# A change to a kernel

A Trainium2 kernel in raw Bass. Each change is traced through the code before it is run; then its result is given, and at the end why.

## The inputs

From the reference program:

~~~python
kernel_name = 'mk_conv_attn_hybrid_d4_conv_nchw256_r4_712b72'
~~~

The reference program's inputs, by name, type and shape:

~~~text
x: float32 [32, 64, 16, 16]
L0_conv_W: float32 [64, 4]
L0_conv_b: float32 [64]
L1_conv_Wq: float32 [64, 64]
L1_conv_bq: float32 [64]
L1_conv_Wkv: float32 [128, 64]
L1_conv_bkv: float32 [128]
L1_conv_Wproj: float32 [64, 64]
L1_conv_bproj: float32 [64]
L1_conv_dwc_w: float32 [8, 1, 5, 5]
L1_conv_dwc_b: float32 [8]
L1_conv_scale_param: float32 [1, 1, 64]
L2_attn_fc_w: float32 [64, 64]
L2_attn_fc_b: float32 [64]
L2_attn_score_w: float32 [64]
L2_ffn_gate_w: float32 [64, 16]
L2_ffn_gate_b: float32 [16]
L2_ffn_w1: float32 [16, 64, 128]
L2_ffn_w2: float32 [16, 64, 128]
L2_ffn_w3: float32 [16, 128, 64]
L3_attn_qkv_w: float32 [64, 1024]
L3_attn_qkv_b: float32 [1024]
L3_attn_lunchbox: float32 [64, 32]
L3_attn_proj_w: float32 [512, 64]
L3_attn_proj_b: float32 [64]
L3_ffn_gate_w: float32 [64, 16]
L3_ffn_gate_b: float32 [16]
L3_ffn_w1: float32 [16, 64, 128]
L3_ffn_w2: float32 [16, 64, 128]
L3_ffn_w3: float32 [16, 128, 64]
~~~

## The kernel

This version passes the check below. Parts that the changes do not touch are left out, as marked.

~~~python
from contextlib import ExitStack
import numpy as np
import concourse.bass as bass
from concourse import mybir
F32 = mybir.dt.float32
F32R = mybir.dt.float32r
ALU = mybir.AluOpType
ACT = mybir.ActivationFunctionType
AX = mybir.AxisListType
B, C, HH, WW = 32, 64, 16, 16
N = HH * WW
P = 128
Q = B // 2
# ... lines 14 to 16 left out
E, HID = 16, 128
H3 = 8
# ... lines 19 to 24 left out
    def then(ins):
        n[0] += 1
        ins.then_inc(sem, 1)
        eng.wait_ge(sem, n[0])
    return then
def bcast(ap, shape):
    return ap.to_broadcast(shape)
def stage_norm(nc, sem, A, K, Xc, xn, wqkv, brow, wproj, rowk, epsv):
    with ExitStack() as st:
        def sb(name, shape, dt=F32):
            return st.enter_context(nc.sbuf_tensor(name, shape, dt))
        ps = st.enter_context(nc.psum_tensor("n_ps", [P, 8, BANK], F32))
# ... lines 37 to 59 left out
        with nc.Block() as block:
            @block.sync
            def _(sp):
                sp.dma_start(sp_[:, 0, :], A["L1_conv_scale_param"].rearrange("a b c -> (a b) c").to_broadcast([P, C])
# ... lines 64 to 67 left out
                for k, src in enumerate((A["L1_conv_bq"][0:C], A["L1_conv_bkv"][0:C], A["L1_conv_bkv"][C:2 * C])):
                    for b2 in range(2):
                        sp.dma_start(brow[0:1, k, b2, :], src.rearrange("(a c) -> a c", a=1)).then_inc(bias_in, 16)
                for name in ("fold", "iota", "fill", "reset", "upper"):
# ... lines 72 to 83 left out
            def _(act):
# ... lines 85 to 89 left out
                act.dma_start(K["ident"][:], A["k_ident"]).then_inc(big_w, 16)
                for half in range(2):
                    act.dma_start(w1[0:C, half, :], A["L1_conv_Wq"]).then_inc(big_w, 16)
                    act.dma_start(w1[C:P, half, :], A["L1_conv_Wkv"][0:C, :]).then_inc(big_w, 16)
                    act.dma_start(w2[0:C, half, :], A["L1_conv_Wkv"][C:2 * C, :]).then_inc(big_w, 16)
                    act.dma_start(w2[C:P, half, :], A["L1_conv_Wproj"]).then_inc(big_w, 16)
# ... lines 96 to 105 left out
            def _(pe):
# ... lines 107 to 111 left out
                pe.transpose(ps[:, 1, 0:P], w1[:].rearrange("p a c -> p (a c)"), K["ident"][:])
                pe.transpose(ps[:, 1, P:2 * P], w2[:].rearrange("p a c -> p (a c)"), K["ident"][:]).then_inc(wt_ready, 1)
# ... lines 114 to 120 left out
            def _(dve):
# ... lines 122 to 141 left out
                for g in range(G):
                    dve.wait_ge(x_in[g], 16)
                    xg = Xc[:, g * QG:(g + 1) * QG, :]
                    then(dve.tensor_tensor(xg, xg, ps[:, 0, 0:N].unsqueeze(1).to_broadcast([P, QG, N]), ALU.add))
# ... lines 146 to 167 left out
                dve.tensor_tensor(b4, b4, sp_[0:1, 7:8, :].to_broadcast([1, 4, C]), ALU.mult)
# ... lines 169 to 176 left out
def stage_qkv(nc, sem, A, K, xn, wqkv, brow, rowk, epsv, QKf, V, FM, S):
    with ExitStack() as st:
        def sb(name, shape, dt=F32):
            return st.enter_context(nc.sbuf_tensor(name, shape, dt))
        ps = st.enter_context(nc.psum_tensor("q_ps", [P, 8, BANK], F32))
# ... lines 182 to 189 left out
        mm, qk_ev, v_ev, ones = sem("q_mm"), sem("q_evac"), sem("q_vev"), sem("q_ones")
# ... lines 191 to 198 left out
        with nc.Block() as block:
            @block.sync
            def _(sp):
                sp.dma_start(sely[:], A["k_sely"]).then_inc(loaded, 16)
                sp.dma_start(dwb[:], A["L1_conv_dwc_b"].rearrange("(a d) -> a d", a=1).to_broadcast([P, HD])
                             ).then_inc(loaded, 16)
            @block.tensor
            def _(pe):
                for i in range(NT2):
                    if i >= 8 and i % 2 == 0:
                        pe.wait_ge(qk_ev, i // 2 - 3)
                    if i >= 8 and i % 4 == 0:
                        pe.wait_ge(v_ev, i // 4 - 1)
# ... lines 212 to 228 left out
                pe.wait_ge(v_ev, Q // 2)
# ... lines 230 to 239 left out
            def _(act):
# ... lines 241 to 265 left out
                for g in range(G):
                    for j in range(g * QG // 2, (g + 1) * QG // 2):
                        act.wait_ge(mm, 2 * j + 2)
                        act.copy(V[:, 2 * j:2 * j + 2, :, 0:2 * C],
                                 ps[:, 4 + j % 2, :].rearrange("p (q a c) -> p q a c", q=2, a=2)).then_inc(v_ev, 1)
# ... lines 271 to 288 left out
            def scale(eng, g, k0):
# ... lines 290 to 293 left out
                eng.tensor_tensor(v, v, f.unsqueeze(3).to_broadcast([P, 2 * QG, 2, C]), ALU.mult)
# ... lines 295 to 304 left out
            def _(dve):
                then = counter(dve, own_v)
                for g in range(G + 3):
                    if g < G:
                        for q in range(g * QG, (g + 1) * QG):
                            dve.wait_ge(mm, q + 1)
                            dve.scalar_tensor_tensor(out=rows(QK[:, q].rearrange("p a c -> p (a c)")), in0=rows(ps[:, q % 4, :]),
                                                     scalar=0.0, in1=epsv[:].unsqueeze(1).to_broadcast([P, 8, C]),
                                                     op0=ALU.max, op1=ALU.add).then_inc(qk_ev, 1)
                    if 0 <= g - 1 < G:
                        r = slice((g - 1) * QG * 8, g * QG * 8)
                        dve.wait_ge(squared, g)
                        dve.tensor_reduce(n2[:, r], rows(S[:, (g - 1) % 2]), AX.X, ALU.add).then_inc(norms, 1)
                        dve.wait_ge(sixth, g)
                        dve.tensor_reduce(n6[:, r], rows(S6[:, (g - 1) % 2]), AX.X, ALU.add).then_inc(norms, 1)
# ... lines 320 to 325 left out
def stage_attend(nc, sem, A, K, Xc, QKf, V, FM, wproj, X, WR, XD, zeros, zeroed):
    with ExitStack() as st:
        def sb(name, shape, dt=F32):
            return st.enter_context(nc.sbuf_tensor(name, shape, dt))
        ps = st.enter_context(nc.psum_tensor("a_ps", [P, 8, BANK], F32))
# ... lines 331 to 337 left out
        oT = sb("a_ot", [P, 2, 2, P])
# ... lines 339 to 341 left out
        nd_mm, y_ready, yf_ready, t_mm, o_ready, pr_mm, pr_ev = (
            sem("a_" + n) for n in ("nm", "yr", "yf", "tm", "or", "pm", "pe"))
        w_loaded, zeros_set = sem("a_wl"), sem("a_zs")
        with nc.Block() as block:
            @block.sync
            def _(sp):
                sp.dma_start(mask[:], A["k_mask"]).then_inc(loaded, 16)
                for b2 in range(2):
                    sp.dma_start(bp[:, b2, :], A["L1_conv_bproj"].rearrange("(a c) -> a c", a=1).to_broadcast([P, C])
                                 ).then_inc(loaded, 16)
                sp.wait_ge(zeros_set, 1)
                for part in range(PARTS):
                    rows = XD[part].rearrange("(p a b) c -> p a (b c)", p=P, b=4)
                    sp.dma_start(rows, zeros[:].unsqueeze(1).to_broadcast(rows.shape)).then_inc(zeroed, 16)
                load_weights(sp, A, "L2_ffn", WR, w_loaded)
            @block.tensor
            def _(pe):
                def kv(q):
                    if q >= 2:
                        pe.wait_ge(kv_ev, q - 1)
                    for par in range(2):
                        ins = pe.matmul(ps[:, 4 + q % 2, 0:2 * C + 1], QKf[:, q, par, 2 * C:4 * C],
                                        V[:, q, par, 0:2 * C + 1], start=(par == 0), stop=(par == 1))
                    ins.then_inc(kv_mm, 1)
                def qt(k):
                    if k >= 2:
                        pe.wait_ge(qt_ev, k - 1)
                    for u in range(4):
                        ins = pe.transpose(ps[:, 2 + k % 2, u * P:(u + 1) * P], QKf[:, 2 * k + u // 2, u % 2, 0:2 * C],
                                           K["ident"][:])
# ... lines 372 to 376 left out
                def numden(q):
# ... lines 378 to 381 left out
                    for par in range(2):
                        ins = pe.matmul(ps[:, q % 2, par * W:(par + 1) * W], QT[:, q, par, :], BD[:, q, :],
                                        start=True, stop=True)
                    ins.then_inc(nd_mm, 1)
                def turn(q):
                    if q == 0:
                        pe.wait_ge(qt_ev, Q // 2)
                    if q >= 2:
                        pe.wait_ge(o_ready, q - 1)
                    pe.wait_ge(yf_ready, q + 1)
                    for par in range(2):
                        ins = pe.transpose(ps[:, 2 + q % 2, par * P:(par + 1) * P], yf[:, q % 2, par], K["ident"][:])
                    ins.then_inc(t_mm, 1)
                def project(q):
                    if q >= 2:
                        pe.wait_ge(pr_ev, q - 1)
                    pe.wait_ge(o_ready, q + 1)
                    for par in range(2):
                        o = ps[:, 6 + q % 2, par * P:(par + 1) * P]
                        pe.matmul(o, Xc[:, q, par:N:2], K["ident"][:], start=True, stop=False)
                        ins = pe.matmul(o, oT[:, q % 2, par], wproj[:].rearrange("p b c -> p (b c)"),
                                        start=False, stop=True)
                    ins.then_inc(pr_mm, 1)
                for i in range(Q + 3):
                    if i < Q:
                        numden(i)
                    if 0 <= i - 2 < Q:
                        turn(i - 2)
                    if 0 <= i - 3 < Q:
                        project(i - 3)
            @block.scalar
            def _(act):
# ... lines 414 to 417 left out
                for q in range(Q):
                    act.wait_ge(t_mm, q + 1)
                    if q >= 2:
                        act.wait_ge(pr_mm, q - 1)
                    act.copy(oT[:, q % 2].rearrange("p a n -> p (a n)"), ps[:, 2 + q % 2, 0:2 * P]).then_inc(o_ready, 1)
            @block.gpsimd
            def _(pool):
                pool.memset(zeros[:], 0.0).then_inc(zeros_set, 1)
                for q in range(Q):
                    pool.wait_ge(y_ready, q + 1)
                    if q >= 2:
                        pool.wait_ge(t_mm, q - 1)
                    pool.tensor_tensor(yf[:, q % 2], y[:, q % 2], FM[:, q], ALU.add).then_inc(yf_ready, 1)
            @block.vector
            def _(dve):
                then = counter(dve, own_v)
                dve.wait_ge(loaded, 48)
                for q in range(Q):
                    dve.wait_ge(kv_mm, q + 1)
                    dve.tensor_tensor(BD[:, q, 0:P], ps[:, 4 + q % 2, 0:P], mask[:], ALU.mult)
                    dve.tensor_tensor(BD[:, q, P:W], mask[:, 0:P:HD], ps[:, 4 + q % 2, P:P + 1].to_broadcast([P, 2 * NH]),
                                      ALU.mult).then_inc(kv_ev, 1)
                def out(q):
                    dve.wait_ge(pr_mm, q + 1)
                    dve.tensor_tensor(X[:, q], ps[:, 6 + q % 2, 0:2 * P].rearrange("p (a n) -> p a n", a=2),
                                      bp[:].rearrange("p b c -> p (b c)").unsqueeze(1).to_broadcast([P, 2, P]),
                                      ALU.add).then_inc(pr_ev, 1)
                for q in range(Q):
# ... lines 446 to 451 left out
                    dve.tensor_tensor(y[:, q % 2].rearrange("p a (h d) -> p a h d", d=HD),
                                      nd[:, :, 0:P].rearrange("p a (h d) -> p a h d", d=HD),
                                      z[:, q % 2].unsqueeze(3).to_broadcast([P, 2, 2 * NH, HD]),
# ... lines 455 to 459 left out
class LayerNorm:
    def __init__(self, nc, sem, st, tag, X, out, done, room=None, sq=None):
        self.X, self.out, self.done = X, out, done
        self.xm = st.enter_context(nc.sbuf_tensor(tag + "xm", [P, Q, 2, 2 * C], F32))[:] if room is None else room
# ... lines 464 to 476 left out
    def pool(self, pool):
        for g in range(G):
            pool.wait_ge(self.mean_done, g + 1)
            pool.tensor_tensor(self.rows(self.xm, g), self.rows(self.X, g),
                               self.cols(self.mean, g).unsqueeze(2).to_broadcast([P, NT // G, C]),
                               ALU.add).then_inc(self.centered, 1)
    def center(self, dve, g):
        dve.wait_ge(self.mean_done, g + 1)
        dve.tensor_tensor(self.rows(self.xm, g), self.rows(self.X, g),
                          self.cols(self.mean, g).unsqueeze(2).to_broadcast([P, NT // G, C]),
# ... lines 487 to 501 left out
    def sum(self, dve, then, g):
        s = self.cols(self.mean, g)
        then(dve.tensor_reduce(s, self.rows(self.X, g), AX.X, ALU.add))
        dve.tensor_scalar(s, s, -1.0 / C, None, ALU.mult).then_inc(self.mean_done, 1)
    def variance(self, dve, then, g):
        s = self.cols(self.var, g)
        dve.wait_ge(self.squared, g + 1)
        then(dve.tensor_reduce(s, self.sq[:, g % 2].rearrange("p (r c) -> p r c", c=C), AX.X, ALU.add))
# ... lines 510 to 521 left out
    def part_vector(self, dve, then, part, more=lambda g: None):
        groups = (2 * part, 2 * part + 1)
        for step in (self.sum, lambda dve, then, g: self.center(dve, g), self.variance, self.normalize):
            for g in groups:
                step(dve, then, g)
# ... lines 527 to 536 left out
def load_weights(sp, A, L, WR, loaded):
    for k in range(2):
        for n, w in enumerate(("_w1", "_w2")):
# ... lines 540 to 543 left out
def plain_norm_out(ln_of, xn):
    def out(g):
        ln, k = ln_of(), NT // G
        return [(ln.rows(ln.xm if xn is None else xn, g), ln.rows(ln.xm, g), ln.r[:, g * k:(g + 1) * k].unsqueeze(2).to_broadcast([P, k, C]))]
    return out
def stage_pool(nc, sem, A, K, X):
    with ExitStack() as st:
        def sb(name, shape, dt=F32):
            return st.enter_context(nc.sbuf_tensor(name, shape, dt))
        ps = st.enter_context(nc.psum_tensor("p_ps", [P, 8, BANK], F32))
# ... lines 554 to 573 left out
        ln = LayerNorm(nc, sem, st, "p_", X, plain_norm_out(lambda: ln, H), normed)
        def by_batch(t, par):
            return t[:, :, par, :].rearrange("p q (b c) -> p c q b", b=2)
        with nc.Block() as block:
# ... lines 578 to 593 left out
            def _(pe):
                pe.wait_ge(loaded, 96)
                pe.transpose(ps[:, 7, 0:C], wf[:].rearrange("p a c -> p (a c)"), K["ident"][0:C, 0:C]).then_inc(w_mm, 1)
                for k in range(Q // 2):
# ... lines 598 to 600 left out
                    for u in range(4):
                        ins = pe.transpose(ps[:, k % 2, u * P:(u + 1) * P], H[:, 2 * k + u // 2, u % 2, :], K["ident"][:])
# ... lines 603 to 616 left out
            def _(act):
# ... lines 618 to 628 left out
                for par in range(2):
                    act.copy(AE[:, par].rearrange("p (c b) -> p c b", b=B),
                             co[:, par, 0:1, :].to_broadcast([P, C, B])).then_inc(spread, 1)
            @block.vector
            def _(dve):
# ... lines 634 to 645 left out
                for par in range(2):
                    ins = dve.tensor_tensor_scan(m[:, par, 1:B + 1], e[:, par], e[:, par], -3e38, ALU.max, ALU.max)
# ... lines 648 to 651 left out
                for par in range(2):
                    ins = dve.tensor_tensor_scan(s[:, par, 1:B + 1], ex[:, par, 0], ex[:, par, 1], 0.0,
# ... lines 654 to 659 left out
                for par in range(2):
                    cb = co[:, par, 1, :].rearrange("p (q b) -> p q b", b=2).unsqueeze(1).to_broadcast([P, C, Q, 2])
                    ins = dve.tensor_tensor(BH[:, par].rearrange("p (c q b) -> p c q b", q=Q, b=2),
                                            by_batch(H, par), cb, ALU.mult)
                then(ins)
                for par in range(2):
                    dve.wait_ge(spread, par + 1)
                    ins = dve.tensor_tensor_scan(BH[:, par], AE[:, par], BH[:, par], 0.0, ALU.mult, ALU.add)
                then(ins)
                for par in range(2):
                    dve.tensor_tensor(by_batch(X, par), by_batch(X, par),
                                      BH[:, par].rearrange("p (c q b) -> p c q b", q=Q, b=2), ALU.add)
BS = 256
PARTS = 2
TH = NT // PARTS
UNIT = 2
NU = -(-(2 * TH * P // BS + E - 1) // UNIT)
NBLK = NU * UNIT
WC = 2 * HID + C
class Mixture:
    def __init__(self, nc, sem, kept, A, K, X, L, WR, XD, YD, GY_last):
        def sb(name, shape, dt=F32):
            return kept.enter_context(nc.sbuf_tensor(L + name, shape, dt))
        self.nc, self.A, self.K, self.X, self.L, self.WR, self.XD, self.YD = nc, A, K, X, L, WR, XD, YD
        self.mx = sb("mx", [P, PARTS, 6, TH])
        self.slot = sb("slot", [P, PARTS, 2, TH], mybir.dt.int32)
        self.owner = sb("owner", [P, PARTS, NU, UNIT], mybir.dt.int32)
        self.gw, self.gb, self.gwr = sb("gw", [P, E]), sb("gb", [P, E]), sb("gwr", [P, 2, E], F32R)
# ... lines 688 to 694 left out
        self.counted, self.ranked, self.owned, self.slotted = sems("cn", "rk", "ow", "sl")
        self.scattered = sems(*(f"sc{h}" for h in range(PARTS)))
        self.gathered = sems(*(f"ga{j}" for j in range(PARTS * 4)))
        self.ln = LayerNorm(nc, sem, kept, L, X, plain_norm_out(lambda: self.ln, None), self.normed, room=0, sq=0)
    def routing_room(self, st, tag, parts, ps, xm=None, sq=None, **lent):
# ... lines 700 to 703 left out
        self.ps = ps
        self.ln.xm = sb("xm", [P, Q // PARTS, 2, 2 * C])[:] if xm is None else xm
        self.ln.sq = sb("sq", [P, 2, QG * 4 * C])[:] if sq is None else sq
        for part in parts:
            self.HL[part] = sb(f"hl{part}", [P, TH, 2, C])
        self.XS = sb("xs", [P, 4, 4 * P], F32R)
        self.lg, self.key, self.one1 = sb("lg", [P, TH, E]), sb("key", [P, TH, E]), sb("one1", [P, TH, E])
        self.tot, self.cum, self.off = sb("tot", [P, E, TH]), sb("cum", [P, E, TH]), sb("off", [P, E, TH])
        self.nbk = sb("nbk", [P, E, TH * P // BS])
        self.blk = sb("blk", [P, 4, E])
        self.own = sb("own", [P, NBLK, E])
        self.ownf = sb("ownf", [P, NBLK])
# ... lines 716 to 756 left out
    def load_gate(self, sp):
        for k in range(2):
            sp.dma_start(self.gw[k * C:(k + 1) * C, :], self.A[self.L + "_gate_w"]).then_inc(self.g_loaded, 16)
        sp.dma_start(self.gb[:], self.A[self.L + "_gate_b"].rearrange("(a c) -> a c", a=1).to_broadcast([P, E])
                     ).then_inc(self.g_loaded, 16)
    def sync(self, sp):
        for part in range(PARTS):
            def fetch(n, j, i):
                self.free(sp, self.w_lo, part, n, 4)
                owners = self.owner[0:1, part, bass.ds(n, 1)].rearrange("p n b -> p (n b)")
                _, experts = self.nc.values_load_multi_w_load_instructions(
                    owners, engines=[mybir.EngineType.SP], min_val=0, max_val=E - 1)
                for b in range(UNIT):
                    sp.dma_start(self.wb[:, j, b:b + 1], self.WR[:, bass.ds(experts[b], 1)]).then_inc(self.w_in[j], 16)
            sp.wait_ge(self.owned, part + 1)
# ... lines 772 to 790 left out
    def route_tensor(self, pe, part):
        ps, K = self.ps, self.K
        TG, KG = NT // G, NT // G // 4
        pe.wait_ge(self.gw_split, 2)
        for g in (2 * part, 2 * part + 1):
            pe.wait_ge(self.lo, g + 1)
            for k in range(g * KG, (g + 1) * KG):
                if k >= 2:
                    pe.wait_ge(self.tr_ev, k - 1)
                for u in range(4):
                    ins = pe.transpose(ps[:, k % 2, u * P:(u + 1) * P],
                                       self.HL[part][:, (4 * k + u) % TH].rearrange("p a c -> p (a c)"), K["ident"][:])
                ins.then_inc(self.tr_mm, 1)
            for t in range(g * TG, (g + 1) * TG):
                pe.wait_ge(self.tr_ev, t // 4 + 1)
                ins = pe.matmul(ps[:, 2 + t // TG, t % TG * 2 * E:(t % TG + 1) * 2 * E],
# ... lines 807 to 815 left out
    def tensor(self, pe):
        ps, K = self.ps, self.K
        for part in range(PARTS):
            def turn(n, j, i):
                self.free(pe, self.xt_out, part, n, 2)
                pe.wait_ge(self.x_in[j % 4], self.filled(part, j, i))
                for s in range(4):
                    ins = pe.transpose(ps[:, j % 2, s * P:(s + 1) * P], self.xb[:, j % 4, s], K["ident"][:])
                ins.then_inc(self.turned, 1)
# ... lines 825 to 839 left out
            def down(n, j):
                self.free(pe, self.y_out, part, n, 2)
                pe.wait_ge(self.h_lo, part * NU + n + 1)
                for s in range(4):
                    o = ps[:, 6 + j % 2, s * P:(s + 1) * P].rearrange("p (a c) -> p a c", a=2)
                    for k, h in enumerate((self.hh, self.hlo)):
# ... lines 846 to 848 left out
            def step(n, j, i):
                if not isinstance(n, int) or n + 3 < NU:
                    turn(n + 3, j + 3, i)
# ... lines 852 to 854 left out
            for n in range(3):
                turn(n, n, 0)
            for n in range(2):
                up(n, n)
            self.steps(pe, step)
    def route_scalar(self, act, part):
        ln, ps = self.ln, self.ps
# ... lines 862 to 875 left out
    def scalar(self, act):
        ps = self.ps
        for part in range(PARTS):
# ... lines 879 to 902 left out
            def step(n, j, i):
# ... lines 904 to 924 left out
            self.steps(act, step)
            store(NU - 1, (NU - 1) % 4)
    def split_gate(self, dve):
        dve.wait_ge(self.g_loaded, 48)
        dve.tensor_copy(self.gwr[:, 0], self.gw[:]).then_inc(self.gw_split, 1)
        dve.wait_ge(self.gw_split, 1)
        dve.tensor_tensor(self.gwr[:, 1], self.gw[:], self.gwr[:, 0].bitcast(F32), ALU.subtract
                          ).then_inc(self.gw_split, 1)
    def route_vector(self, dve, then, part):
        nc, ln, ps, K, mx = self.nc, self.ln, self.ps, self.K, self.mx
        full = [P, TH, E]
        lg, key, one1, blk = self.lg, self.key, self.one1, self.blk
        iota = K["iota"][:, 0:E].unsqueeze(1).to_broadcast(full)
        TG = NT // G
        def low(g):
            dve.wait_ge(self.hi, g + 1)
            hl = self.HL[part][:, g % 2 * TG:(g % 2 + 1) * TG]
            dve.tensor_tensor(hl[:, :, 1, :], ln.rows(ln.xm, g), hl[:, :, 0, :], ALU.subtract).then_inc(self.lo, 1)
        def by_tile(t):
            return t.rearrange("p e t -> p t e")
        ln.part_vector(dve, then, part, low)
        m = mx[:, part]
        def wide(k):
            return m[:, k].unsqueeze(2).to_broadcast(full)
        dve.wait_ge(self.lg_mm, (part + 1) * TH // 4)
        both = ps[:, 2 + 2 * part:4 + 2 * part, :].rearrange("p g (t a e) -> p g t a e", a=2, e=E)
        by_group = lg[:].rearrange("p (g t) e -> p g t e", g=2)
        then(dve.tensor_tensor(by_group, both[:, :, :, 0],
                               self.gb[:].unsqueeze(1).unsqueeze(1).to_broadcast([P, 2, TG, E]), ALU.add))
        then(dve.tensor_tensor(by_group, by_group, both[:, :, :, 1], ALU.add))
        for k, one in ((0, one1), (1, key)):
            then(dve.tensor_reduce(m[:, k], lg[:], AX.X, ALU.max))
            then(dve.tensor_tensor(key[:], lg[:], wide(k), ALU.is_equal))
            then(dve.scalar_tensor_tensor(out=key[:], in0=key[:], scalar=-64.0, in1=iota,
                                          op0=ALU.mult, op1=ALU.add))
            then(dve.tensor_reduce(m[:, 5], key[:], AX.X, ALU.min))
            if k == 1:
                dve.tensor_tensor(m[:, 2], m[:, 1], m[:, 0], ALU.subtract).then_inc(self.exp_in, 1)
            then(dve.tensor_tensor(one[:], key[:], wide(5), ALU.is_equal))
            if k == 0:
                then(dve.scalar_tensor_tensor(out=lg[:], in0=one1[:], scalar=-BIG, in1=lg[:],
                                              op0=ALU.mult, op1=ALU.add))
        dve.tensor_tensor(by_tile(self.tot[:]), one1[:], key[:], ALU.add).then_inc(self.counted, 1)
        dve.wait_ge(self.exp_out, part + 1)
        then(dve.tensor_scalar(m[:, 4], m[:, 3], 1.0, None, ALU.add))
        then(dve.reciprocal(m[:, 4], m[:, 4]))
        then(dve.tensor_tensor(m[:, 5], m[:, 3], m[:, 4], ALU.mult))
        dve.wait_ge(self.ranked, part + 1)
        flat = "p e t -> p (e t)"
        then(dve.tensor_copy(self.off[:].rearrange(flat), ps[:, 7, :]))
        then(dve.tensor_tensor_scan(self.cum[:].rearrange(flat), K["reset"][:], self.off[:].rearrange(flat), 0.0,
                                    ALU.mult, ALU.add))
        n_e = self.cum[:, :, TH - 1:TH]
        nb = self.nbk.shape[2]
        then(dve.tensor_tensor(self.nbk[:], n_e.to_broadcast([P, E, nb]),
                               K["fill"][:, 0:nb].unsqueeze(1).to_broadcast([P, E, nb]), ALU.is_gt))
        then(dve.tensor_reduce(blk[:, 0], self.nbk[:], AX.X, ALU.add))
# ... lines 982 to 993 stand in the diff
        for k, one in ((0, one1), (1, key)):
            then(dve.tensor_tensor(lg[:], one[:], by_tile(self.off[:]), ALU.mult))
# ... lines 996 to 1001 stand in the diff
            def weights(n, j):
                dve.wait_ge(self.w_hi, part * NU + n + 1)
                dve.tensor_tensor(self.wr[:, j % 4, 1], self.wb[:, j % 4], self.wr[:, j % 4, 0].bitcast(F32),
                                  ALU.subtract).then_inc(self.w_lo, 1)
            def product(n, j):
                dve.wait_ge(self.silu, part * NU + n + 1)
                dve.wait_ge(self.up2, part * NU + n + 1)
                self.free(dve, self.h_lo, part, n, 2)
                dve.tensor_tensor(self.hid[:, j % 2], self.gate[:, j % 2], ps[:, 4 + j % 2, :], ALU.mult
                                  ).then_inc(self.prod, 1)
            def rest(n, j):
                dve.wait_ge(self.h_hi, part * NU + n + 1)
                dve.tensor_tensor(self.hlo[:, j % 2], self.hid[:, j % 2], self.hh[:, j % 2].bitcast(F32),
                                  ALU.subtract).then_inc(self.h_lo, 1)
            def result(n, j, i):
                dve.wait_ge(self.down, part * NU + n + 1)
                if not isinstance(n, int) or n >= 4:
                    dve.wait_ge(self.stored[j % 4], self.filled(part, j, i) - 16)
                elif part:
                    dve.wait_ge(self.stored[j % 4], 16 * ((NU + 3 - j) // 4))
                y = ps[:, 6 + j % 2, :].rearrange("p (s a c) -> p s c a", s=4, a=2)
                dve.tensor_reduce(self.yb[:, j % 4].rearrange("p (s c) -> p s c", c=C), y, AX.X, ALU.add
                                  ).then_inc(self.y_out, 1)
            def step(n, j, i):
                peeled = isinstance(n, int)
                if peeled and n >= 1:
                    result(n - 1, (j + 3) % 4, (n - 1) // 4)
                if not peeled:
                    result(n - 1, (j + 3) % 4, i if j else i - 1)
                if not peeled or n + 3 < NU:
                    weights(n + 3, j + 3)
                if not peeled or n + 2 < NU:
                    product(n + 2, j + 2)
                if not peeled or n + 1 < NU:
                    rest(n + 1, j + 1)
            for n in range(3):
                weights(n, n)
            for n in range(2):
                product(n, n)
            rest(0, 0)
            self.steps(dve, step)
            result(NU - 1, (NU - 1) % 4, (NU - 1) // 4)
        for part in range(PARTS - 1):
            self.combine(dve, then, part)
    def combine(self, dve, then, part):
        for j in range(4):
            self.combine_quarter(dve, then, part, j)
    def combine_quarter(self, dve, then, part, j):
# ... lines 1050 to 1052 left out
        x = self.X[:].rearrange("p q a (b c) -> p (q a b) c", b=2)[:, t0:t0 + TQ]
        for k in range(2):
            y = self.GY[part][:, k, j * TQ:(j + 1) * TQ]
            share = self.mx[:, part, 4 + k, j * TQ:(j + 1) * TQ].unsqueeze(2).to_broadcast([P, TQ, C])
            then(dve.tensor_tensor(y, y, share, ALU.mult))
            then(dve.tensor_tensor(x, x, y, ALU.add))
def stage_mixture(nc, sem, mix, first, ready):
    with ExitStack() as st:
        ps = st.enter_context(nc.psum_tensor(mix.L + "ps", [P, 8, BANK], F32))
# ... lines 1062 to 1064 left out
        with nc.Block() as block:
# ... lines 1066 to 1088 left out
            def _(dve):
                then = counter(dve, mix.own_v)
                if not first:
                    mix.split_gate(dve)
# ... lines 1093 to 1095 left out
def stage_linear(nc, sem, A, K, X, WR, mix, mix_next):
    SCALE = 1.0 / 8.0
    BC = 4
    NC3 = B // BC
    KP = NC3 // PARTS
    BP = B // PARTS
    with ExitStack() as st:
        def sb(name, shape, dt=F32):
            return st.enter_context(nc.sbuf_tensor("l_" + name, shape, dt))
        ps = st.enter_context(nc.psum_tensor("l_ps", [P, 8, BANK], F32))
        xn = sb("xn", [P, B // PARTS, 2, C])
        xT = sb("xT", [P, B // PARTS, P])
        sx = sb("sx", [P, B])
        wraw = sb("wraw", [P, 2 * H3, C])
        wv = sb("wv", [P, H3, 2, C])
        praw = sb("praw", [P, 4, C])
        wq = sb("wq", [P, H3, 2, C])
        pw = sb("pw", [P, 4, 2, C], F32R)
        pbias = sb("pbias", [P, 1])
        bq = sb("bq", [P, H3])
        bv = sb("bv", [P, H3])
        lb = sb("lb", [P, 32])
        ls = sb("ls", [P, 1])
        gain = sb("gain", [P, H3, B])
        vg = sb("vg", [P, 4, BC * P])
        vh = sb("vh", [P, 2, H3, BC * P], F32R)
        vl = sb("vl", [P, 2, H3, BC * P], F32R)
        oT = sb("oT", [P, 2, BC, 2, H3, 16])
        loaded, own_v, own_p, normed, zeroed, w_ready = (sem("l_" + n) for n in ("ld", "ov", "op", "nm", "z", "wr"))
        xt_mm, xt_ev, g_mm, g_ready, sx_ready = (sem("l_" + n) for n in ("xm", "xe", "gm", "gr", "sx"))
        v_mm, v_ev, vh_done, vl_done, o_mm, o_ev, t_mm, t_ev = (
            sem("l_" + n) for n in ("vm", "ve", "vh", "vl", "om", "oe", "tm", "te"))
        w_loaded = sem("l_wl")
        def out(g):
            k = NT // G
            pairs = []
            for par in range(2):
                src = ln.xm[:, g % 2 * QG:(g % 2 + 1) * QG, par, :].rearrange("p q (b c) -> p q b c", b=2)
                dst = xn[:, g % 2 * 2 * QG:(g % 2 + 1) * 2 * QG, par, :].rearrange("p (q b) c -> p q b c", b=2)
                r = ln.r[:, g * k:(g + 1) * k].rearrange("p (q a b) -> p q a b", a=2, b=2)[:, :, par, :]
                pairs.append((dst, src, r.unsqueeze(3).to_broadcast([P, QG, 2, C])))
            return pairs
        ln = LayerNorm(nc, sem, st, "l_", X, out, normed,
                       room=xT[:].rearrange("p b n -> p (b n)").rearrange("p (q a c) -> p q a c", a=2, c=2 * C))
        def lend(t, a, b):
            return t[:, a * TH * E:(a + 1) * TH * E].rearrange("p (x y) -> p x y", x=b)
        vgf, oTf = vg[:].rearrange("p k n -> p (k n)"), oT[:].rearrange("p g b a h m -> p (g b a h m)")
        mix_next.routing_room(st, "l", range(1), ps[:], sq=ln.sq, xs=vh[:, 0, 0:4],
                              **{name: lend(vgf, k, TH) for k, name in enumerate(("lg", "key", "one1"))},
                              **{name: lend(oTf, k, E) for k, name in enumerate(("tot", "cum", "off"))},
                              xm=xn[:].rearrange("p b a c -> p (b a c)").rearrange("p (q a c) -> p q a c", a=2, c=2 * C))
        with nc.Block() as block:
            @block.sync
            def _(sp):
                mix_next.load_gate(sp)
                for k in range(2):
                    rows = slice(k * C, (k + 1) * C)
                    sp.dma_start(wraw[rows].rearrange("p a c -> p (a c)"), A["L3_attn_qkv_w"]).then_inc(loaded, 16)
                    bias = A["L3_attn_qkv_b"].rearrange("(s h d) -> s d h", s=2, d=C)
                    sp.dma_start(bq[rows], bias[0], allow_slow_non_contiguous=True).then_inc(loaded, 16)
                    sp.dma_start(bv[rows], bias[1], allow_slow_non_contiguous=True).then_inc(loaded, 16)
                    sp.dma_start(lb[rows], A["L3_attn_lunchbox"]).then_inc(loaded, 16)
                sp.dma_start(praw[:], A["L3_attn_proj_w"].rearrange("(j p) o -> p j o", p=P)).then_inc(loaded, 16)
                sp.wait_ge(zeroed, 1)
                sp.dma_start(pbias[0:C], A["L3_attn_proj_b"].rearrange("(o a) -> o a", a=1)).then_inc(loaded, 16)
                load_weights(sp, A, "L3_ffn", WR, w_loaded)
            @block.gpsimd
            def _(pool):
                pool.memset(pbias[:], 0.0).then_inc(zeroed, 1)
                mix.gather(pool, PARTS - 1)
                mix_next.scatter(pool, 0)
            @block.tensor
            def _(pe):
                def channel_major(k):
                    pe.wait_ge(normed, k // 2 + 1)
                    if k >= 2:
                        pe.wait_ge(xt_ev, k - 1)
                    for u in range(4):
                        ins = pe.transpose(ps[:, k % 2, u * P:(u + 1) * P],
                                           xn[:, (4 * k + u) % BP].rearrange("p a c -> p (a c)"), K["ident"][:])
                    ins.then_inc(xt_mm, 1)
                def sums(part):
                    pe.wait_ge(w_ready, 4)
                    pe.wait_ge(sx_ready, part + 1)
                    for h in range(H3):
# ... lines 1181 to 1231 stand in the diff
                        pe.wait_ge(t_ev, 2 * KP)
                        mix_next.route_tensor(pe, 0)
            @block.scalar
            def _(act):
                def high(k, h):
                    n = k * H3 + h
                    act.wait_ge(v_ev, n + 1)
                    if k >= 2:
                        act.wait_ge(o_mm, 2 * (k - 1))
                    act.copy(vh[:, k % 2, h], vg[:, n % 4]).then_inc(vh_done, 1)
                def out_rows(k, half):
                    act.wait_ge(o_mm, 2 * k + half + 1)
                    if k >= 2:
                        act.wait_ge(t_mm, k - 1)
                    src = ps[:, 3 + 2 * (k % 2) + half, :].rearrange("p (h b m a) -> p a h b m", h=4, b=BC, a=2)
                    for par in range(2):
                        act.activation(oT[:, k % 2, :, par, 4 * half:4 * half + 4, :].rearrange("p b h m -> p h b m"),
                                       src[:, par], ACT.Identity, bias=pbias[:]).then_inc(o_ev, 1)
                for part in range(PARTS):
                    ln.part_scalar(act, part)
                    for k in range(part * KP, (part + 1) * KP):
                        act.wait_ge(xt_mm, k + 1)
                        act.copy(xT[:, 4 * (k % KP):4 * (k % KP) + 4].rearrange("p b n -> p (b n)"), ps[:, k % 2, :]).then_inc(xt_ev, 1)
                    for k in range(part * KP, (part + 1) * KP):
                        for h in range(H3):
                            high(k, h)
                            if k % KP and h in (3, 7):
                                out_rows(k - 1, h // 4)
                    for half in range(2):
                        out_rows((part + 1) * KP - 1, half)
                    if part == 0:
                        mix_next.route_scalar(act, 0)
            @block.vector
            def _(dve):
                then = counter(dve, own_v)
                then(dve.memset(wv[:], 0.0))
                dve.wait_ge(loaded, 160)
                for k in range(2):
                    rows = slice(k * C, (k + 1) * C)
                    dve.tensor_copy(wv[rows, :, k, :], wraw[rows, H3:2 * H3, :]).then_inc(w_ready, 1)
                dve.tensor_copy(wq[:], wraw[:, 0:H3, :].unsqueeze(2).to_broadcast([P, H3, 2, C])).then_inc(w_ready, 1)
                then(dve.tensor_copy(pw[:, :, 0, :], praw[:]))
                dve.tensor_tensor(pw[:, :, 1, :], praw[:], pw[:, :, 0, :].bitcast(F32), ALU.subtract).then_inc(w_ready, 1)
                then(dve.tensor_reduce(ls[:], lb[:], AX.X, ALU.add))
                then(dve.tensor_scalar(ls[:], ls[:], SCALE, None, ALU.mult))
                then(dve.tensor_scalar(bq[:], bq[:], float(N), None, ALU.mult))
                def gains(part):
                    b = slice(part * BP, (part + 1) * BP)
                    dve.wait_ge(xt_ev, (part + 1) * KP)
                    dve.tensor_reduce(sx[:, b], xT[:], AX.X, ALU.add).then_inc(sx_ready, 1)
                    dve.wait_ge(g_mm, part + 1)
                    then(dve.tensor_tensor(gain[:, :, b], ps[:, 2, 0:H3 * BP].rearrange("p (h b) -> p h b", b=BP),
                                           bq[:].unsqueeze(2).to_broadcast([P, H3, BP]), ALU.add))
                    then(dve.tensor_scalar(gain[:, :, b], gain[:, :, b], ls[:], None, ALU.mult))
                def value(n):
                    k, h = n // H3, n % H3
                    dve.wait_ge(v_mm, n + 1)
                    if n >= 4:
                        dve.wait_ge(vl_done, n - 3)
                    dve.scalar_tensor_tensor(
                        out=vg[:, n % 4].rearrange("p (b n) -> p b n", b=BC),
                        in0=ps[:, n % 2, :].rearrange("p (b n) -> p b n", b=BC), scalar=bv[:, h:h + 1],
                        in1=gain[:, h, BC * k:BC * (k + 1)].unsqueeze(2).to_broadcast([P, BC, P]),
                        op0=ALU.add, op1=ALU.mult).then_inc(v_ev, 1)
                def low(n):
                    dve.wait_ge(vh_done, n + 1)
                    dve.tensor_tensor(vl[:, n // H3 % 2, n % H3], vg[:, n % 4], vh[:, n // H3 % 2, n % H3].bitcast(F32),
# ... lines 1299 to 1309 stand in the diff
                        mix.combine(dve, then, part)
                    ln.part_vector(dve, then, part)
                    gains(part)
                    value(part * KP * H3)
                    for n in range(part * KP * H3, (part + 1) * KP * H3):
                        if (n + 1) % (KP * H3):
                            value(n + 1)
                        low(n)
                        k = n // H3
                        if n % H3 == H3 - 1 and k % KP >= 2:
                            residual(k - 2)
                    residual((part + 1) * KP - 2)
                    residual((part + 1) * KP - 1)
def stage_out(nc, sem, K, X, out, mix):
    with ExitStack() as st:
        ps = st.enter_context(nc.psum_tensor("o_ps", [P, 4, BANK], F32))
        Y = st.enter_context(nc.sbuf_tensor("o_y", [P, Q, N], F32))
        mm, ev, stored, added = (sem("o_" + n) for n in ("mm", "ev", "st", "ad"))
        out_v = out.rearrange("(q b) c y w -> (b c) q (y w)", b=2)
        with nc.Block() as block:
            @block.gpsimd
            def _(pool):
                mix.gather(pool, PARTS - 1)
            @block.tensor
            def _(pe):
                for k in range(Q // 2):
                    if k >= 4:
                        pe.wait_ge(ev, k - 3)
                    if k >= 4:
                        pe.wait_ge(added, 4 * (k - 3))
                    for u in range(4):
                        ins = pe.transpose(ps[:, k % 4, u * P:(u + 1) * P], X[:, 2 * k + u // 2, u % 2, :], K["ident"][:])
                    ins.then_inc(mm, 1)
            def move(eng, copy, k):
                eng.wait_ge(mm, k + 1)
                copy(Y[:, 2 * k:2 * k + 2].rearrange("p q (n a) -> p q a n", a=2),
                     ps[:, k % 4, :].rearrange("p (q a n) -> p q a n", q=2, a=2)).then_inc(ev, 1)
            @block.scalar
            def _(act):
                for k in range(Q // 2):
                    move(act, act.copy, k)
            @block.vector
            def _(dve):
                mix.combine(dve, counter(dve, added), PARTS - 1)
            @block.sync
            def _(sp):
                for k in range(Q // 2):
                    sp.wait_ge(ev, k + 1)
                    sp.dma_start(out_v[:, 2 * k:2 * k + 2, :], Y[:, 2 * k:2 * k + 2, :]).then_inc(stored, 16)
                sp.wait_ge(stored, 16 * (Q // 2))
def build(nc, A, out):
    with ExitStack() as ctx:
# ... lines 1362 to 1371 left out
        X = sb("X", [P, Q, 2, 2 * C])
        K = {"ident": sb("ident", [P, P]), "fold": sb("fold", [P, C]), "iota": sb("iota", [P, NBLK]),
             "row0": sb("row0", [P, P]), "fill": sb("fill", [P, TH * P // BS]), "reset": sb("reset", [P, E * TH]),
             "upper": sb("upper", [P, P]), "ones": sb("ones", [P, P])}
        XD = [nc.dram_tensor(f"blocks_x{h}", (NBLK * BS, P), F32, kind="Internal").ap() for h in range(PARTS)]
        YD = [nc.dram_tensor(f"blocks_y{h}", (NBLK * BS, C), F32, kind="Internal").ap() for h in range(PARTS)]
        zeroed = nc.alloc_semaphore(name="zeroed")
        with ExitStack() as st:
# ... lines 1380 to 1386 left out
            with ExitStack() as st2:
# ... lines 1388 to 1393 left out
                stage_qkv(nc, sem, A, K, xn, wqkv, brow, rowk, epsv, QKf, V, FM,
                          S=X[:].rearrange("p (g q) a c -> p g (q a c)", g=2))
            WR = ctx.enter_context(nc.sbuf_tensor("WR", [P, E, WC], F32, side="right"))
            zeros = ctx.enter_context(nc.sbuf_tensor("zeros", [P, 4 * P], F32, side="right"))
            stage_attend(nc, sem, A, K, Xc, QKf, V, FM, wproj, X, WR, XD, zeros, zeroed)
        reuse()
        stage_pool(nc, sem, A, K, X)
        GY_last = sb("gy_last", [P, 2, TH, C])
        mix1 = Mixture(nc, sem, ctx, A, K, X, "L2_ffn", WR, XD, YD, GY_last)
        stage_mixture(nc, sem, mix1, 0, (zeroed, 16 * PARTS))
        reuse(keep=mix1.gathered)
        mix2 = Mixture(nc, sem, ctx, A, K, X, "L3_ffn", WR, XD, YD, GY_last)
        kept = list(used)
        stage_linear(nc, sem, A, K, X, WR, mix1, mix2)
# ... lines 1408 to 1410 left out
        stage_out(nc, sem, K, X, out, mix2)
def shape_constants():
    pos = np.zeros((5, 4, P), np.float32)
    for r in range(P):
        for j in range(4):
            n = (r % C) * 4 + j
            jj, ii = np.float32(n % WW) / np.float32(WW - 1), np.float32(n // WW) / np.float32(HH - 1)
            pos[:, j, r] = (jj, ii, np.float32(1) - jj, np.float32(1) - ii, 1)
# ... lines 1419 to 1430 left out
    return {
# ... lines 1432 to 1434 left out
        "k_iota": np.tile(np.arange(NBLK, dtype=np.float32), (P, 1)),
        "k_fill": np.tile(np.arange(TH * P // BS, dtype=np.float32) * BS, (P, 1)),
        "k_reset": np.tile((np.arange(E * TH) % TH > 0).astype(np.float32), (P, 1)),
# ... lines 1438 to 1457 left out
~~~

## The check

Each version is built for the chip and then run in the instruction-level simulator with its race detector on. The run must end, and the outputs must be finite and agree with the reference within bounds. A version can fail by a data race, a semaphore race, a deadlock, NaN or inf, wrong values, a read of memory that it has not written, or a refusal by the build. The simulator fills memory that was never written with NaN and refuses most reads of bytes that still belong to an earlier tile.

## Change 1, to the kernel above

~~~diff
--- before.py
+++ after.py
@@ -982,12 +982,6 @@
         then(dve.tensor_tensor_scan(blk[:, 1], K["ones"][:, 0:E], blk[:, 0], 0.0, ALU.mult, ALU.add))
         then(dve.tensor_tensor(blk[:, 2], blk[:, 1], blk[:, 0], ALU.subtract))
         then(dve.tensor_scalar(blk[:, 3], blk[:, 2], float(BS), None, ALU.mult))
-        wide_b = [P, NBLK, E]
-        then(dve.tensor_tensor(self.own[:], blk[:, 1].unsqueeze(1).to_broadcast(wide_b),
-                               K["iota"][:, 0:NBLK].unsqueeze(2).to_broadcast(wide_b), ALU.is_le))
-        then(dve.tensor_reduce(self.ownf[:], self.own[:], AX.X, ALU.add))
-        then(dve.tensor_scalar(self.ownf[:], self.ownf[:], float(E - 1), None, ALU.min))
-        dve.tensor_copy(self.owner[:, part].rearrange("p n b -> p (n b)"), self.ownf[:]).then_inc(self.owned, 1)
         then(dve.tensor_tensor(self.off[:], self.cum[:], self.off[:], ALU.subtract))
         then(dve.tensor_tensor(self.off[:], self.off[:], blk[:, 3].unsqueeze(2).to_broadcast([P, E, TH]), ALU.add))
         then(dve.tensor_tensor(self.off[:].rearrange(flat), self.off[:].rearrange(flat), ps[:, 6, :], ALU.add))
@@ -996,6 +990,12 @@
             then(dve.tensor_reduce(self.slotf[:], lg[:], AX.X, ALU.add))
             dve.tensor_copy(self.slot[:, part, k], self.slotf[:]).then_inc(self.slotted, 1)
             dve.wait_ge(self.slotted, 2 * part + k + 1)
+        wide_b = [P, NBLK, E]
+        then(dve.tensor_tensor(self.own[:], blk[:, 1].unsqueeze(1).to_broadcast(wide_b),
+                               K["iota"][:, 0:NBLK].unsqueeze(2).to_broadcast(wide_b), ALU.is_le))
+        then(dve.tensor_reduce(self.ownf[:], self.own[:], AX.X, ALU.add))
+        then(dve.tensor_scalar(self.ownf[:], self.ownf[:], float(E - 1), None, ALU.min))
+        dve.tensor_copy(self.owner[:, part].rearrange("p n b -> p (n b)"), self.ownf[:]).then_inc(self.owned, 1)
     def vector(self, dve, then):
         ps = self.ps
         for part in range(PARTS):
@@ -1181,51 +1181,50 @@
                         ins = pe.matmul(ps[:, 2, h * BP:(h + 1) * BP], wq[:, h].rearrange("p a c -> p (a c)"),
                                         sx[:, part * BP:(part + 1) * BP], start=True, stop=True)
                     ins.then_inc(g_mm, 1)
-                def values(k):
-                    for h in range(H3):
-                        n = k * H3 + h
-                        if n >= 2:
-                            pe.wait_ge(v_ev, n - 1)
-                        if k % KP == 0 and h < 2:
-                            pe.wait_ge(xt_ev, k + KP)
-                        pe.matmul(ps[:, n % 2, :], wv[:, h].rearrange("p a c -> p (a c)"),
-                                  xT[:, BC * (k % KP):BC * (k % KP + 1)].rearrange("p b n -> p (b n)"), start=True, stop=True
-                                  ).then_inc(v_mm, 1)
-                def project(k):
-                    if k >= 2:
-                        pe.wait_ge(o_ev, 4 * (k - 1))
-                    for half in range(2):
-                        o = ps[:, 3 + 2 * (k % 2) + half, :]
+                def value(n):
+                    k, h = n // H3, n % H3
+                    if n >= 2:
+                        pe.wait_ge(v_ev, n - 1)
+                    if k % KP == 0 and h < 2:
+                        pe.wait_ge(xt_ev, k + KP)
+                    pe.matmul(ps[:, n % 2, :], wv[:, h].rearrange("p a c -> p (a c)"),
+                              xT[:, BC * (k % KP):BC * (k % KP + 1)].rearrange("p b n -> p (b n)"), start=True, stop=True
+                              ).then_inc(v_mm, 1)
+                def project(k, step):
+                    half, jj = step // 4, step % 4
+                    if jj == 0:
+                        if k >= 2:
+                            pe.wait_ge(o_ev, 4 * (k - 1))
                         pe.wait_ge(vl_done, k * H3 + (half + 1) * H3 // 2)
-                        for jj in range(4):
-                            for part, v in enumerate((vh, vl)):
-                                v = v[:, k % 2].rearrange("p h n -> p (h n)")
-                                ins = pe.matmul(o, pw[:, jj].rearrange("p a c -> p (a c)"),
-                                                v[:, half * 2048 + jj:(half + 1) * 2048:4],
-                                                start=(jj == 0 and part == 0), stop=(jj == 3 and part == 1))
+                    for part, v in enumerate((vh, vl)):
+                        v = v[:, k % 2].rearrange("p h n -> p (h n)")
+                        ins = pe.matmul(ps[:, 3 + 2 * (k % 2) + half, :], pw[:, jj].rearrange("p a c -> p (a c)"),
+                                        v[:, half * 2048 + jj:(half + 1) * 2048:4],
+                                        start=(jj == 0 and part == 0), stop=(jj == 3 and part == 1))
+                    if jj == 3:
                         ins.then_inc(o_mm, 1)
-                def turn(k):
-                    pe.wait_ge(o_ev, 4 * (k + 1))
-                    if k >= 1:
-                        pe.wait_ge(t_ev, 2 * k)
-                    for b in range(BC):
-                        for par in range(2):
-                            ins = pe.matmul(ps[:, 7, (2 * b + par) * C:(2 * b + par + 1) * C],
-                                            oT[:, k % 2, b, par].rearrange("p h m -> p (h m)"), K["fold"][:],
-                                            start=True, stop=True)
-                    ins.then_inc(t_mm, 1)
+                def turn(k, step):
+                    b, par = step // 2, step % 2
+                    if step == 0:
+                        pe.wait_ge(o_ev, 4 * (k + 1))
+                        if k >= 1:
+                            pe.wait_ge(t_ev, 2 * k)
+                    ins = pe.transpose(ps[:, (7, 2)[b // 2], step % 4 * P:(step % 4 + 1) * P],
+                                       oT[:, k % 2, b, par].rearrange("p h m -> p (h m)"), K["ident"][:])
+                    if step == 7:
+                        ins.then_inc(t_mm, 1)
                 for part in range(PARTS):
                     for k in range(part * KP, (part + 1) * KP):
                         channel_major(k)
                     sums(part)
-                    values(part * KP)
-                    for k in range(part * KP, (part + 1) * KP):
-                        if (k + 1) % KP:
-                            values(k + 1)
-                        project(k)
-                        if k % KP:
-                            turn(k - 1)
-                    turn((part + 1) * KP - 1)
+                    for k in range(part * KP - 1, (part + 1) * KP + 1):
+                        for step in range(H3):
+                            if k + 1 < (part + 1) * KP:
+                                value((k + 1) * H3 + step)
+                            if part * KP <= k < (part + 1) * KP:
+                                project(k, step)
+                            if k - 1 >= part * KP:
+                                turn(k - 1, step)
                     if part == 0:
                         pe.wait_ge(v_ev, KP * H3)
                         pe.wait_ge(o_ev, 4 * KP)
@@ -1299,11 +1298,15 @@
                                       ALU.subtract).then_inc(vl_done, 1)
                 def residual(k):
                     dve.wait_ge(t_mm, k + 1)
-                    for u in range(2):
-                        x = X[:, 2 * k + u].rearrange("p a (b c) -> p a b c", b=2)
-                        t = ps[:, 7, u * 4 * C:(u + 1) * 4 * C].rearrange("p (b a c) -> p a b c", b=2, a=2)
-                        dve.tensor_tensor(x, x, t, ALU.add).then_inc(t_ev, 1)
-                mix_next.split_gate(dve)
+                    for half in range(2):
+                        for u in range(2):
+                            x = X[:, 2 * k + u].rearrange("p a (b c) -> p a b c", b=2)
+                            t = ps[:, (7, 2)[u], :].rearrange("p (b a h c) -> p h a b c", b=2, a=2, h=2)[:, half]
+                            ins = dve.tensor_tensor(x, x, t, ALU.add)
+                            if half:
+                                ins.then_inc(t_ev, 1)
+                        if not half:
+                            then(ins)
                 for part in range(PARTS):
                     if part == PARTS - 1:
                         mix_next.route_vector(dve, then, 0)
~~~

### Trace

1. The diff, hunk by hunk.
- Hunk 1, `route_vector`: the block that writes `own`, `ownf`, `owner` and increments `owned` moves from after `blk[:, 3]` to the end, past the two `slot` rounds.
- Hunk 2, `stage_linear` tensor queue: `values`, `project` and `turn` become per-step functions and are interleaved. `turn` uses transposes with `K["ident"]` into banks 7 and 2 in place of fold matmuls into bank 7. Semaphores touched: `v_ev`, `xt_ev`, `v_mm`, `o_ev`, `vl_done`, `o_mm`, `t_ev`, `t_mm`.
- Hunk 3, `stage_linear` vector queue: `residual` adds two halves from banks 7 and 2, with `then` between them. The line `mix_next.split_gate(dve)` before `for part in range(PARTS)` is deleted, and no plus line brings it back.

2. Hunk 1. The moved block reads `blk[:, 1]` and `K["iota"]`. Between the old and new places the code writes `off`, `lg`, `slotf` and `slot`, not `blk`. `blk[:, 1]` was written under `then`, so its value is complete. The last copy still increments `owned` once per part, and the SP queue waits `self.owned, part + 1`. The slot rounds wait on `slotted`, which the vector queue itself increments, so nothing there depends on `owned`. The values are unchanged.

3. Hunk 2, shapes. NC3 = 8, KP = 4, H3 = 8. `oT[:, k % 2, b, par]` is [128, (h m) = 128]. Its transpose is [128 rows (h m), 128 columns], the columns being (half, c). Steps 0 to 3 (b = 0, 1) fill bank 7 and steps 4 to 7 (b = 2, 3) fill bank 2, at columns `step % 4 * P`, which ends at 512. The `residual` view `(b a h c)` with b=2, a=2, h=2, c=64 also covers 512 columns and adds h = 0 and h = 1, which is what the fold by `K["fold"]` did. All operands are fp32. Each addition takes one PSUM input and one SBUF input, and the destination is SBUF, so the operands are legal.

4. Hunk 2, accumulation groups. Does interleaving let one group's start clear another's bits? `project` holds a group open in bank 3 + 2(k%2) + half, i.e. 3 to 6. `value` uses 0 and 1, `turn` 7 and 2. The Trainium skill's PSUM page says a first matmul clears bits only in its own bank, so the open group keeps its bits.

5. Bank 2 is also the bank of `sums`. `gains(0)` reads it on the vector queue before any `value`. `turn(0)` waits `o_ev` 4, which needs `o_mm`, which needs `vl_done`, issued later on that queue after waits on `gain`; so the read is over. `sums(1)` waits `sx_ready` 2, incremented in `gains(1)`. That comes after residual(3) of part 0 and after `route_vector`, which reads banks 2 and 3. That order is closed too.

6. Interleave, is there a cycle of waits? Take part 0.
- k = -1: value(0..7), each n waiting `v_ev` n-1.
- k = 0: value(8) waits `v_ev` 7, then project(0,0) waits `vl_done` 4. The vector queue needs v_mm 5 for value(4), already issued.
- k = 1: value(16), project(1,0) waits `vl_done` 12, turn(0,0) waits `o_ev` 4. The scalar queue gives those at high(1,3) and high(1,7), needing `v_ev` 16; value(15) was issued in k = 0 and `o_mm` 2 too.
- k = 2: turn(1,0) waits `o_ev` 8 and `t_ev` 2. residual(0) follows value(24) and low(23). value(24) is issued at step 0 before turn(1,0), low(23) needs `vh_done` 24 with `o_mm` 2, and residual(0) needs `t_mm` 1, given in k = 1.
- k = 3: turn(2,0) waits `o_ev` 12 and `t_ev` 4. residual(1) follows low(31), which needs values issued in k = 2, and `t_mm` 2.
- k = 4: turn(3,0) waits `o_ev` 16 and `t_ev` 6. residual(2) needs `t_mm` 3, given in k = 3.
This schedule runs through without a cycle.

7. Reuse of `oT`, `vh` and `vl`: `out_rows(k)` waits `t_mm, k - 1`, incremented at step 7 of turn(k-2). `high(k)` waits `o_mm, 2 * (k - 1)`, both halves of project(k-2). `low(n)` inherits that through `vh_done`. No overwrite is open.

8. Residual: `t_ev` rises only for half 1, twice per k, so after residual(k) it is 2(k+1), matching `pe.wait_ge(t_ev, 2 * k)` and `pe.wait_ge(t_ev, 2 * KP)` = 8. Half 1 rereads X written by half 0; `then(ins)` waits on the second half-0 addition, and the two additions go in one in-order queue. The skill calls the vector queue strict FIFO, and the first addition is separated from its reader by another vector instruction and that wait. Nothing certain to fail is seen here.

9. The deleted `mix_next.split_gate(dve)`. Who else performs it for mix2? Its body increments `self.gw_split` twice, after `g_loaded` 48, and writes `gwr[:, 0]` and `gwr[:, 1]`. Printed callers: `stage_mixture`, under `if not first`, and the deleted line. In `stage_linear`, `mix_next.load_gate(sp)` still loads the gate, and the printed vector queue has no other call; `route_vector`, `part_vector` and `combine` do not touch `gw_split`.

10. The waiter: at the end of part 0 the tensor queue calls `mix_next.route_tensor(pe, 0)`, whose first wait is `pe.wait_ge(self.gw_split, 2)`. The semaphore belongs to the mix2 object. mix1's increments went to mix1's own, and `reuse(keep=mix1.gathered)` names only `gathered` as kept. The creation line (688 to 694) and the body of `reuse` are left out. A later `stage_mixture` for mix2 opens its block after this one, so a call there could not help.

11. The consequence: `gw_split` stays 0 and the tensor queue stops. No `lg_mm` increment comes, so the vector queue, entering part 1, stops in `route_vector(dve, then, 0)`: in `part_vector` it can proceed, then `dve.wait_ge(self.lg_mm, (part + 1) * TH // 4)` never passes. `slotted` never arrives for the scatter either. The block cannot end. The unwritten `gwr` would be read only after the stuck wait, so it is never reached.

12. Weighing: the regrouped tensor schedule and the moved owner block hold on the printed lines. The missing gate split is certain on every schedule and is met at the end of part 0 of the linear stage. The forecast is a hang, the tensor queue waiting for `gw_split` to reach 2.

Verdict before the run: it deadlocks (chance of passing: 3 in 100).

### Result

The version deadlocked.

~~~text
DeadlockException: Deadlock detected!
simulate(): machine quiescent with 21 timeline(s) still parked — deadlock:
  core 0 I-6311: parked on SemWait { wait: SyncWait { sync_type: semaphore, id: 114, ant_name: Some("L3_ffnsl"), wait_mode: sem_ge_imm, wait_value: Some(2), wait_reg: None }, receive_overhead_ns: 8 }
  core 0 I-6719: parked on SemWait { wait: SyncWait { sync_type: semaphore, id: 102, ant_name: Some("L3_ffngs"), wait_mode: sem_ge_imm, wait_value: Some(2), wait_reg: None }, receive_overhead_ns: 12 }
  core 0 I-7186: parked on SemWait { wait: SyncWait { sync_type: semaphore, id: 106, ant_name: Some("L3_ffntm"), wait_mode: sem_ge_imm, wait_value: Some(1), wait_reg: None }, receive_overhead_ns: 8 }
  core 0 I-7616: parked on SemWait { wait: SyncWait { sync_type: semaphore, id: 108, ant_name: Some("L3_ffnlm"), wait_mode: sem_ge_imm, wait_value: Some(8), wait_reg: None }, receive_overhead_ns: 7 }
[cut]
~~~

## Trying a fix

Steps 9 to 11 found it: `L3_ffngs` awaited at 2 is the gate split nobody performs, and `L3_ffnlm` at 8 and `L3_ffnsl` at 2 follow. `L3_ffntm` at 1 is likely the transposes behind it. The message is cut. A repair restores the deleted call before the part loop.

~~~diff
--- before.py
+++ after.py
@@ -1308,4 +1308,5 @@
                         if not half:
                             then(ins)
+                mix_next.split_gate(dve)
                 for part in range(PARTS):
                     if part == PARTS - 1:
~~~

The vector queue again raises `gw_split` twice, once `load_gate` has delivered its three transfers, so `route_tensor` can pass and `lg_mm` follows. No count elsewhere moves and no memory is added. The risk is a fault that the hang hid, in part 1 of the interleaved schedule or in the two-half addition; both waits and bank uses check out on the printed lines. Chance of passing: 92 in 100.

The patched version passed the check.

The run confirms that the restored call ends the hang and that no second fault lay behind it in this check; the patched version was not run on a chip. The patch cures the fault and gives up nothing of the change. The interleaved schedule, the two-half addition and the moved `owner` block passed only together, so none is proven alone. Reading `L3_ffntm` as the transposes' semaphore is a guess at left-out lines, marked likely.

## Why change 1 failed

The rule comes from the code: a wait whose only increments are gone cannot pass, whatever order the queues run in. Before the change, `mix_next.split_gate(dve)` stood ahead of the part loop on the vector queue. It supplied both increments, and also the contents of `gwr`, which the gate matmuls presumably read; their operand lines are left out. A chip would hang too, since the Trainium skill's page on hangs lists unsatisfiable semaphore waits as a cause (not run).

The trace in hindsight. The forecast was right. Steps 9 to 11 decided it, and they hold: the deleted call, its two increments, the wait for 2, and the stuck `lg_mm` wait.

The patched version keeps the interleaved tensor schedule, the transposes into banks 7 and 2 and the moved `owner` block, so the doubts of steps 2 to 8 are settled for the check, not for a chip. Step 10 left the creation of the semaphore and the body of `reuse` open, as left-out lines. The message settles it: the wait on the gate split never passed, so no carried-over value met it.

To carry over. When a diff rewrites a helper next to a setup call, look for minus lines with no plus line to match. For each deleted call, list the semaphores that it increments and find every wait on them, per object where a class has several instances.
